# A change to a kernel

A Trainium2 kernel in raw Bass. Each change is traced through the code before it is run; then its result is given, and at the end why.

## The inputs

From the reference program:

~~~python
kernel_name = 'mk_conv_preact_d2_conv_nchw256_r2_909901'
_drawn_inputs = setup_inputs
def setup_inputs(seed: int=0):
    np.random.seed(seed)
    _w = jnp.asarray
    def _rec_inputs():
        import jax
        import jax.numpy as jnp
        _gk = jax.random.key(seed)
        x = -0.000125 + 0.9999 * jax.random.normal(jax.random.fold_in(_gk, 1), (2, 128, 128, 128), jnp.float32)
        return x
    x = _rec_inputs()
    def _L0_conv_setup():
        import jax, jax.numpy as jnp
        import numpy as np
        DIM = 128
        NUM_HEADS = 16
        WS = 8
        key = jax.random.key(seed)
        ks = jax.random.split(key, 6)
        B, C, H, W = (2, DIM, 128, 128)
        std = 1.0 / np.sqrt(C)
        x = jax.random.normal(ks[0], (B, C, H, W), dtype=jnp.float32)
        ac_w = jax.random.normal(ks[1], (C,), dtype=jnp.float32) * std
        ac_b = jax.random.normal(ks[2], (C,), dtype=jnp.float32) * 0.01
        qkv_w = jax.random.normal(ks[3], (3 * C, C), dtype=jnp.float32) * std
        proj_w = jax.random.normal(ks[4], (C, C), dtype=jnp.float32) * std
        proj_b = jax.random.normal(ks[5], (C,), dtype=jnp.float32) * 0.01
        return {'x': x, 'ac_w': ac_w, 'ac_b': ac_b, 'qkv_w': qkv_w, 'proj_w': proj_w, 'proj_b': proj_b}
    _L0_conv_all = _L0_conv_setup()
    _L0_conv_in = {k: v for k, v in _L0_conv_all.items() if k in ('ac_w', 'ac_b', 'qkv_w', 'proj_w', 'proj_b')}
    del _L0_conv_all
    def _L1_conv_setup():
        import jax, jax.numpy as jnp
        import numpy as np
        key = jax.random.key(seed)
        k1, k2, k3 = jax.random.split(key, 3)
        B, C, H, Wd = (16, 128, 56, 56)
        inp = jax.random.normal(k1, (B, C, H, Wd), dtype=jnp.float32)
        W = jax.random.normal(k2, (C, C, 3, 3), dtype=jnp.float32) / np.sqrt(C * 9)
        bias = jax.random.uniform(k3, (C, 1, 1), dtype=jnp.float32)
        return {'inp': inp, 'W': W, 'bias': bias}
    _L1_conv_all = _L1_conv_setup()
    _L1_conv_in = {k: v for k, v in _L1_conv_all.items() if k in ('W', 'bias')}
    del _L1_conv_all
    return {'x': x, 'L0_conv_ac_w': _L0_conv_in['ac_w'], 'L0_conv_ac_b': _L0_conv_in['ac_b'], 'L0_conv_qkv_w': _L0_conv_in['qkv_w'], 'L0_conv_proj_w': _L0_conv_in['proj_w'], 'L0_conv_proj_b': _L0_conv_in['proj_b'], 'L1_conv_W': _L1_conv_in['W'], 'L1_conv_bias': _L1_conv_in['bias']}
def setup_inputs(seed=0):
    import zlib
    import numpy as np
    out = dict(_drawn_inputs(seed))
    spreads = {}
    factors = {'L0_conv_ac_b': 40.345, 'L0_conv_proj_b': 5.661}
    for name, (base, spread) in spreads.items():
        noise = np.random.default_rng([zlib.crc32(name.encode()), seed]).standard_normal(out[name].shape)
        drawn = base * np.exp(spread * noise) if base else spread * noise
        out[name] = jnp.asarray(drawn.astype(out[name].dtype))
    for name, factor in factors.items():
        out[name] = (out[name] * factor).astype(out[name].dtype)
    return out
~~~

## The kernel

This version passes the check below. Parts that the changes do not touch are left out, as marked.

~~~python
from contextlib import ExitStack
import concourse.bass as bass
from concourse import mybir
F32 = mybir.dt.float32
F16 = mybir.dt.float16
ALU = mybir.AluOpType
ACT = mybir.ActivationFunctionType
AX = mybir.AxisListType
P = 128
BATCH = 2
C = 128
SIDE = 128
PIX = SIDE * SIDE
HEADS, HD, WS = 16, 8, 8
WIN = WS * WS
GROUPS, GC = 32, 4
EPS = 1e-5
UW = 8
UT = UW * WIN
UCOL = UW * WS
ACROSS = SIDE // UCOL
UNITS = PIX // UT
HR, HG, HJ = 2, 4, 2
PAIRS = UW // 2
EACH = UW // PAIRS
PARTS = 3
ROWS = HJ * HD * PARTS
HROWS = HD * PARTS
HP = HEADS // 2
VC = 4 * HD
HALF = 256
BUFS = 3
FIRST = 5
LAST = 3
G_MAX = 6.0
PAIR_MAX = 4096.0
QKV_SCALE = PAIR_MAX / (G_MAX * C)
CONV_SCALE = 256.0
TINY = 1e-12
CROWS = 8
CUNITS = SIDE // CROWS
XROWS = CROWS + 1
RING = 2 * CROWS + 2
OUTS = 2
WIDE = SIDE + 2
TAPS = 9
PLANES = 4
ROW_TAPS = 3
MATS = PLANES * ROW_TAPS
LOADS = 8
AHEAD = 8
W_AT = -4
SEAM_G = UNITS + 4
SIDE_T = 26
def build(nc, x, ac_w, ac_b, qkv_w, proj_w, proj_b, conv_w, conv_b, out):
    stackd = nc.dram_tensor("stack_scratch", [BUFS, 2, P, PARTS, UT], F16, kind="Internal").ap()
    ctx = ExitStack()
    with ctx:
        def sb(name, shape, dt=F32):
            return ctx.enter_context(nc.sbuf_tensor(name, shape, dt))
# ... lines 61 to 65 left out
        g_hi, g_lo = (g_both[:, :].bitcast(F16)[:, k * BUFS * UT:(k + 1) * BUFS * UT].rearrange("p (s t) -> p s t", s=BUFS)
                      for k in range(2))
        w_hi = sb("w_hi", [P, 3, P], F16)
        w_lo = sb("w_lo", [P, 3, P], F16)
        pw = sb("pw", [P, P])
        c_hi = sb("c_hi", [P, MATS, P], F16)
        c_lo = sb("c_lo", [P, MATS, P], F16)
        adds = sb("adds", [P, HJ, VC])
        ident = sb("ident", [P, P])
        share = sb("share", [P, P])
        vecs = sb("vecs", [P, 4])
        st = sb("st", [P, UNITS, 6])
        side_st = sb("side_st", [P, UNITS, 6])
        sc = sb("sc", [P, 24])
        cf = sb("cf", [P, 12])
# ... lines 81 to 87 left out
        def part(at, n):
            return work[:, at:at + n]
# ... lines 90 to 109 left out
        ps = ctx.enter_context(nc.psum_tensor("ps", [P, 8, 512], F32))
        S_B, ST_B, PV_B, GA, GB = 0, 2, 4, 6, 7
        M_B = PV_B + 1
        NORM, SIDE_NORM, SIDE_SC = 0, ST_B, 12
        names = {}
        def sem(name, per=1):
            s = ctx.enter_context(nc.semaphore(name))
            names[name] = (s, per)
            return s
        aff_done = sem("aff_done"); gpre_done = sem("gpre_done"); g32_done = sem("g32_done")
        g_hi_done = sem("g_hi_done"); g_lo_done = sem("g_lo_done")
        q_done = sem("q_done"); k_done = sem("k_done"); v_done = sem("v_done")
        q_hi_done = sem("q_hi_done"); q_lo_done = sem("q_lo_done")
        k_hi_done = sem("k_hi_done"); k_lo_done = sem("k_lo_done")
        v_out = sem("v_out", 4)
        q_sent = sem("q_sent", 32); k_sent = sem("k_sent", 32)
        q_in = sem("q_in", 64); k_in = sem("k_in", 32)
        s_done = sem("s_done", 4); max_done = sem("max_done", 4)
        mt_done = sem("mt_done"); m_hi_done = sem("m_hi_done"); m_lo_done = sem("m_lo_done")
        m_in = sem("m_in", 64)
        st_done = sem("st_done", 4); exp_done = sem("exp_done", 4); pv_done = sem("pv_done", 4)
# ... lines 131 to 145 left out
        COUNTED = [n for n in names if n not in (
            "w_in pool_set pe_step act_step dve_step coef_ready pads_zero "
            "amax_done diag_done scaled_done aggr_done gmean_done dev_done gvar_done log_done root_done side_read weights_done mixed_done".split()) and not n.startswith("x_in")]
        def after(eng, s, unit, k=None):
            name = next(n for n, (h, _) in names.items() if h is s)
            per = names[name][1]
            eng.wait_ge(s, unit * per + (AHEAD * per + (per if k is None else k)))
        def pixels(u):
            return (u // ACROSS) * WS, (u % ACROSS) * UCOL
        def slot(d):
            return d % BUFS
        def side_halves(i):
            if i in (-3, -1):
                return range(0, 4) if i == -3 else range(4, 6)
            if 0 <= i < SIDE_T:
                return range(6 + 26 * i // SIDE_T, 6 + 26 * (i + 1) // SIDE_T)
            return range(0)
        def side_strip(k):
            return (k + 2) % CUNITS
        block = ctx.enter_context(nc.Block())
        def iterations(b, one, late=None, at=0):
            for i in range(0 if b else -FIRST, UNITS + LAST):
                if i == at and late:
                    late()
                def live(lead):
                    d = i + lead
                    return 0 <= d < (UNITS if b or i >= UNITS else BATCH * UNITS)
                one(i, (i + b * UNITS) % BUFS, live)
        def conv_units(one):
            for t in range(CUNITS):
                one(t, t == 0, t == CUNITS - 1)
        def carries(b, t):
            return b * (CUNITS // 2 - 1) + (t - 1) // 2
        def ring_rows(t):
            at = CROWS * (t % 2)
            return slice(at + (1 if t == 0 else 2), at + RING - CROWS)
        def new_rows(t):
            return slice(0 if t == 0 else 1, XROWS)
        def column(t, s):
            return cx[:, new_rows(t), s:s + SIDE - 1:2]
        def outputs(buf, s):
            return buf.rearrange("p r (c e) -> p (r c) e", e=2)[:, :, s]
        def halves(buf):
            return buf.rearrange("p r (c e) -> p e (r c)", e=2)
        def v_heads(c, e):
            return ps[64 * e:64 * e + 64, GA, :].rearrange("p (a c k j d) -> p a c k j d", a=PAIRS, c=2, j=HJ, d=HD)[:, :, c, :, :, :]
        def v_columns(c, e, buf):
            return v_ext[64 * c:64 * c + 64, buf, e:UW:2, :, 0:HJ + 1:HJ, HD * c:HD * c + HD]
        A_SLOPE, A_OFF, A_MEAN, C_SLOPE, C_OFF, C_MINUS = 0, 1, 2, 3, 4, 5
        S_QKV, S_CONV, R_QKV, R_CONV, R_EXP, R_RES, R_MINUS, R_EPS = 0, 1, 2, 3, 4, 5, 6, 8
        @block.sync
        def _(sp):
# ... lines 198 to 208 left out
            sp.wait_ge(pool_set, 9)
            for b in range(BATCH):
                def write(which, d, md, lo, sent):
                    after(sp, lo, d)
                    to = stackd[md, which]
                    sp.dma_start(to[:, 0:2, :], qk[:, 2 * which:2 * which + 2, :]).then_inc(sent, 16)
                    sp.dma_start(to[:, 2, :], qk[:, 1 + which, :]).then_inc(sent, 16)
                def queries_in(d, md):
                    after(sp, q_sent, d)
                    after(sp, st_done, d - BUFS)
                    after(sp, q_in, d - 1)
                    q_rows = stackd[md, 0].rearrange("(r g j d) s t -> r j (d s) g t", r=HR, g=HG, j=HJ)
                    for r in range(HR):
                        for j in range(HJ):
                            at = 64 * r + HROWS * j
                            sp.dma_start(q_bd[at:at + HROWS, md, r, :, j, :], q_rows[r, j]).then_inc(q_in, 16)
                def keys_in(d, md):
                    after(sp, k_sent, d)
                    after(sp, st_done, d - BUFS)
                    after(sp, k_in, d - 1)
                    k_rows = stackd[md, 1].rearrange("(r g a) s t -> r (a s) g t", r=HR, g=HG)
                    for r in range(HR):
                        sp.dma_start(k_pl[64 * r:64 * r + ROWS, md, :, :], k_rows[r]).then_inc(k_in, 16)
                def maxima(d, md):
                    after(sp, m_lo_done, d)
                    after(sp, st_done, d - BUFS)
                    for r in range(HR):
                        for k in range(2):
                            at = 64 * r + ROWS + k
                            sp.dma_start(q_bd[at:at + 1, md, r, :, :, :].rearrange("o g j (a t) -> o (g j a) t", a=PAIRS),
                                         m_pair[32 * r:32 * r + 32, k, :]).then_inc(m_in, 16)
                def one(i, m, live):
                    n = i + b * UNITS
                    for k in side_halves(i - 1) if b == 0 else ():
                        if k % 2 and k // 2 + 2 < CUNITS:
                            side_load(k // 2 + 2)
                    if live(3):
                        queries_in(n + 3, slot(n + 3))
                        keys_in(n + 3, slot(n + 3))
                    if n != UNITS - 1:
                        onward(n, live)
                def onward(n, live):
                    if live(2):
                        maxima(n + 2, slot(n + 2))
                    if live(4):
                        after(sp, q_in, n + 1)
                        write(0, n + 4, slot(n + 4), q_lo_done, q_sent)
                        after(sp, k_in, n + 1)
                        write(1, n + 4, slot(n + 4), k_lo_done, k_sent)
                def side_load(k):
                    after(sp, side_done, k - 2)
                    row = side_strip(k) * CROWS
                    sp.dma_start(ahead[k % 2].rearrange("p (r c) -> p r c", r=CROWS),
                                 x[1, :, row:row + CROWS, :]).then_inc(side_in[k % 2], 16)
                def refill(t):
                    after(sp, out_done[t % 2], t // 2)
                    after(sp, next_in, t - 1)
                    sp.dma_start(img[:, t * CROWS:t * CROWS + CROWS, :],
                                 x[1, :, t * CROWS:t * CROWS + CROWS, :]).then_inc(next_in, 16)
# ... lines 268 to 270 left out
                else:
                    onward(UNITS - 1, lambda lead: True)
                iterations(b, one, late=(lambda: refill(CUNITS - 1)) if b else None, at=2)
                def conv_one(t, top, bottom):
                    n = t + b * CUNITS
                    more = b + 1 < BATCH
                    after(sp, cadd_done, n)
                    after(sp, out_done[n % 2], n // 2 - 1)
                    sp.dma_start(out[b, :, t * CROWS:t * CROWS + CROWS, :], img[:, t * CROWS:t * CROWS + CROWS, :]).then_inc(out_done[n % 2], 16)
                    if more and t:
                        refill(t - 1)
                conv_units(conv_one)
            for e in range(2):
                after(sp, out_done[e], BATCH * CUNITS // 2 - 1)
        @block.gpsimd
        def _(pool):
# ... lines 287 to 314 left out
            for j in range(HJ):
                for c in range(2):
                    at = 2 * HD * j + HD * c
                    g.memset(adds[64 * c:64 * c + 64, j, at:at + HD], 1.0).then_inc(pool_set, 1)
                    pool.wait_ge(pool_set, 12 + 2 * j + c)
            for b in range(BATCH):
                def quotient(d, h):
                    after(pool, quot_out, d, h + 1)
                    after(pool, proj_done, d - 1)
                    g.tensor_scalar(near[h], near[h], -2.0, None, ALU.add).then_inc(less_done, 1)
                    after(pool, less_done, d, h + 1)
                    g.tensor_tensor(o_n[:, HALF * h:HALF * h + HALF], near[h], scaled[h], ALU.mult).then_inc(o_done, 1)
                def weak_part(d):
                    after(pool, g_hi_done, d)
                    g.tensor_tensor(g_lo[:, slot(d), :], gated[:, 1, :], g_hi[:, slot(d), :], ALU.subtract).then_inc(g_lo_done, 1)
                def one(i, m, live):
                    n = i + b * UNITS
                    if live(-2):
                        quotient(n - 2, 1)
                    if live(3) and n + 3 != SEAM_G - 1:
                        weak_part(n + 3)
                    if live(-3):
# ... lines 337 to 343 left out
                def residual(t, n):
                    c = c_out[n % OUTS].rearrange("p r (c e) -> p (r c) e", e=2)
                    x1 = img[:, t * CROWS:t * CROWS + CROWS, :].rearrange("p r (c e) -> p (r c) e", e=2)
                    after(pool, sums_out, n)
                    if t + 3 < CUNITS:
                        after(pool, planes_done, n + 3, 2)
                    g.tensor_tensor(x1[:, :, 0], c[:, :, 0], x1[:, :, 0], ALU.add).then_inc(cadd_done, 1)
                    if t + 3 < CUNITS:
                        after(pool, planes_done, n + 3, 4)
                    g.tensor_tensor(x1[:, :, 1], x1[:, :, 1], c[:, :, 1], ALU.subtract).then_inc(cadd_done, 1)
                def conv_one(t, top, bottom):
                    if top and b + 1 < BATCH:
                        weak_part(SEAM_G - 1)
                    residual(t, t + b * CUNITS)
                conv_units(conv_one)
        @block.scalar
        def _(act):
# ... lines 361 to 365 left out
            def root(k, column, bank):
                act.wait_ge(gvar_done, k + 1)
                a.activation(sc[:, column + 5:column + 6], ps[:, bank + 1, 0:1], ACT.Ln, bias=ws[:, R_EPS:R_EPS + 1]).then_inc(log_done, 1)
                act.wait_ge(log_done, k + 1)
                a.activation(sc[:, column + 6:column + 7], sc[:, column + 5:column + 6], ACT.Exp, scale=-0.5).then_inc(root_done, 1)
            act.wait_ge(pe_step, 3)
            a.copy(w_hi[:, :, :], ps[:, 0, 0:3 * P].rearrange("p (t d) -> p t d", t=3)).then_inc(act_step, 1)
            act.wait_ge(pe_step, 4)
            a.copy(pw[:, :], ps[:, 1, 0:P]).then_inc(act_step, 1)
            for b in range(BATCH):
                if b == 0:
                    root(0, 0, NORM)
                def exps(d, p):
                    h = p // 2
                    after(act, st_done, d, p + 1)
                    after(act, pv_done, d - 1, 2 * h + 2)
                    a.activation(probs[h][:, p % 2, :], ps[:, ST_B:ST_B + 2, :].rearrange("p w t -> p (w t)"), ACT.Exp,
                                 scale=ws[:, R_EXP:R_EXP + 1]).then_inc(exp_done, 1)
                def guesses(d, h):
                    after(act, pv_done, d, 2 * h + 2)
                    after(act, quot_out, d - 1, h + 1)
                    a.activation(guess[h], ps[:, PV_B + h, HALF:2 * HALF], ACT.Ln).then_inc(ln_done, 1)
                    after(act, ln_done, d, h + 1)
                    a.activation(guess[h], guess[h], ACT.Exp, scale=-1.0).then_inc(guess_done, 1)
                def strong_part(d):
                    after(act, g32_done, d)
                    after(act, v_done, d - BUFS)
                    a.copy(g_hi[:, slot(d), :], gated[:, 1, :]).then_inc(g_hi_done, 1)
                def strong_keys(d):
                    after(act, k_done, d)
                    after(act, k_sent, d - 1)
                    a.copy(qk[:, 2, :], ps[:, GB, :]).then_inc(k_hi_done, 1)
                def strong_queries(d):
                    after(act, q_done, d)
                    after(act, q_sent, d - 1)
                    a.copy(qk[:, 1, :], ps[:, GA, :]).then_inc(q_hi_done, 1)
                def value_copies(d):
                    if d == 0:
                        act.wait_ge(pool_set, 10)
                    after(act, v_done, d)
                    after(act, pv_done, d - BUFS)
                    for c, e in ((0, 0), (0, 1), (1, 0), (1, 1)):
                        a.copy(v_columns(c, e, slot(d)), v_heads(c, e)).then_inc(v_out, 1)
                def strong_weights():
                    for j in range(MATS // 4):
                        act.wait_ge(pe_step, 5 + j)
                        a.copy(c_hi[:, 4 * j:4 * j + 4, :], ps[:, 2 + j, :].rearrange("p (t d) -> p t d", d=P)).then_inc(act_step, 1)
                def one(i, m, live):
                    n = i + b * UNITS
                    if live(-1):
                        exps(n - 1, 3)
# ... lines 417 to 436 left out
                    if live(1):
                        after(act, mt_done, n + 1)
                        after(act, m_in, n)
                        a.mul(m_pair[:, 0, :], ps[0:PAIRS * HEADS, M_B, 0:P], 1.0 / PAIR_MAX).then_inc(m_hi_done, 1)
                    if live(3):
                        strong_queries(n + 3)
# ... lines 443 to 447 left out
                def bases(n):
                    after(act, conv_done, n, 2)
                    after(act, cadd_done, n - OUTS)
                    for e, (col, bias) in enumerate(((R_CONV, vecs[:, 3:4]), (R_MINUS, cf[:, C_MINUS:C_MINUS + 1]))):
                        a.activation(outputs(c_out[n % OUTS], e), ps[:, PLANES * (n % 2) + 1, :], ACT.Identity,
                                     scale=ws[:, col:col + 1], bias=bias).then_inc(base_out, 1)
                def conv_one(t, top, bottom):
                    n = t + b * CUNITS
                    def normed(t, n):
                        after(act, planes_done, n - 1)
                        last = XROWS - (1 if t == CUNITS - 1 else 0)
                        r = slice(new_rows(t).start, last)
                        a.activation(cx[:, r, 1:1 + SIDE], img[:, t * CROWS + r.start:t * CROWS + r.stop, :],
                                     ACT.Identity, scale=cf[:, C_SLOPE:C_SLOPE + 1], bias=cf[:, C_OFF:C_OFF + 1]).then_inc(cx_done, 1)
                    def high(i, t, n):
                        after(act, planes_done, n, i + 1)
                        if t % 2 == 0:
                            after(act, conv_done, n - 1, i + 1)
                        elif t > 1:
                            after(act, carried, carries(b, t - 2))
                        a.copy(x_hi[:, i, ring_rows(t), :], plane[i][:, new_rows(t), :]).then_inc(x_hi_done, 1)
                    if top:
                        act.wait_ge(coef_ready, 7 + b)
                        normed(t, n)
                        for i in range(PLANES):
                            high(i, t, n)
                        normed(t + 1, n + 1)
                    if not top:
                        bases(n - 1)
                    if not bottom:
                        for i in range(PLANES):
                            high(i, t + 1, n + 1)
                    if t + 2 < CUNITS:
                        normed(t + 2, n + 2)
                    if bottom:
                        bases(n)
                conv_units(conv_one)
        @block.vector
        def _(dve):
            v = nc.vector
            chain = [0]
            def link(ins):
                chain[0] += 1
                ins.then_inc(dve_step, 1)
                dve.wait_ge(dve_step, chain[0])
            dve.wait_ge(w_in, 16 * 8)
            v.tensor_reduce(am[:, 0:1], raw_qkv, AX.XY, ALU.max, apply_absolute_value=True).then_inc(amax_done, 1)
            v.tensor_reduce(am[:, 1:2], raw_conv, AX.XY, ALU.max, apply_absolute_value=True).then_inc(amax_done, 1)
            dve.wait_ge(pe_step, 1)
            link(v.tensor_reduce(am[0:2, 2:3], ps[0:2, 0, 0:P], AX.X, ALU.max))
# ... lines 498 to 512 left out
            def weights():
                taps = [raw_conv[:, :, k:TAPS:3].rearrange("p i k -> p k i") for k in range(3)]
                link(v.tensor_scalar(raw_conv, raw_conv, ws[:, S_CONV:S_CONV + 1], None, ALU.mult))
                v.tensor_scalar(middle, taps[1], 0.5, None, ALU.mult)
                link(v.tensor_tensor(outer, taps[0], taps[2], ALU.add))
                for e, op in enumerate((ALU.add, ALU.subtract)):
                    v.scalar_tensor_tensor(out=mixed[:, e, :, :], in0=outer, scalar=0.5, in1=middle, op0=ALU.mult,
                                           op1=op).then_inc(mixed_done, 1)
            def weak_weights():
                for j in range(MATS // 4):
                    dve.wait_ge(act_step, 3 + j)
                    v.tensor_tensor(c_lo[:, 4 * j:4 * j + 4, :], ps[:, 2 + j, :].rearrange("p (t d) -> p t d", d=P),
                                    c_hi[:, 4 * j:4 * j + 4, :], ALU.subtract).then_inc(weights_done, 1)
            flat = img[:, :, :].rearrange("p r c -> p (r c)")
            for i in range(UNITS):
                if i == 2:
                    dve.wait_ge(act_step, 1)
                    link(v.tensor_tensor(w_lo[:, :, :], ps[:, 0, 0:3 * P].rearrange("p (t d) -> p t d", d=P), w_hi[:, :, :], ALU.subtract))
                dve.wait_ge(x_in[i * LOADS // UNITS], 16)
                stats = v.bn_stats(st[:, i, :], flat[:, i * UT:(i + 1) * UT])
            link(stats)
            def gather(column, stats):
                v.bn_aggr(sc[:, column:column + 2], stats[:, :, :].rearrange("p u s -> p (u s)")).then_inc(aggr_done, 1)
            def spread(k, column, bank):
                mean, var, gm, dev, t0 = (sc[:, column + j:column + j + 1] for j in (0, 1, 2, 3, 7))
                dve.wait_ge(gmean_done, k + 1)
                link(v.tensor_tensor(t0, mean, ps[:, bank, 0:1], ALU.subtract))
                v.scalar_tensor_tensor(out=dev, in0=t0, scalar=t0, in1=var, op0=ALU.mult, op1=ALU.add).then_inc(dev_done, 1)
                link(v.tensor_copy(gm, ps[:, bank, 0:1]))
                return gm
            def slope_of(k, column, gv, slope):
                r, t0, t1 = (sc[:, column + j:column + j + 1] for j in (6, 7, 8))
                dve.wait_ge(root_done, k + 1)
                link(v.tensor_tensor(t0, r, r, ALU.mult))
                link(v.scalar_tensor_tensor(out=t1, in0=gv, scalar=EPS, in1=t0, op0=ALU.add, op1=ALU.mult))
                link(v.tensor_scalar(t0, t1, -0.5, 1.5, ALU.mult, ALU.add))
                link(v.tensor_tensor(slope, r, t0, ALU.mult))
            def affine(k, column, gv):
                gm, r, t0, t1 = (sc[:, column + j:column + j + 1] for j in (2, 9, 7, 8))
                slope_of(k, column, gv, r)
                link(v.tensor_tensor(t0, r, vecs[:, 0:1], ALU.mult))
                v.tensor_copy(cf[:, A_MEAN:A_MEAN + 1], gm).then_inc(coef_ready, 1)
                link(v.scalar_tensor_tensor(out=t1, in0=t0, scalar=gm, in1=vecs[:, 1:2], op0=ALU.mult, op1=ALU.subtract))
                v.tensor_tensor(cf[:, A_SLOPE:A_SLOPE + 1], t0, r, ALU.mult).then_inc(coef_ready, 1)
                v.tensor_scalar(cf[:, A_OFF:A_OFF + 1], t1, r, -1.0, ALU.mult, ALU.mult).then_inc(coef_ready, 1)
            for b in range(BATCH):
                if b == 0:
                    gather(0, st)
# ... lines 561 to 564 left out
                def image_part(d):
                    row, col = pixels(d % UNITS)
                    if UNITS <= d < SEAM_G:
                        return ahead[row // CROWS].rearrange("p (r c) -> p r c", r=CROWS)[:, :, col:col + UCOL]
                    return img[:, row:row + WS, col:col + UCOL]
                def sloped(d):
                    if d >= SEAM_G:
                        after(dve, next_in, (d - UNITS) // ACROSS)
                    after(dve, g32_done, d - 1)
                    v.tensor_scalar(pixel_order, image_part(d), cf[:, A_SLOPE:A_SLOPE + 1], cf[:, A_OFF:A_OFF + 1],
                                    ALU.mult, ALU.add).then_inc(aff_done, 1)
                def multiplied(d):
                    after(dve, aff_done, d)
                    v.scalar_tensor_tensor(out=pixel_order, in0=image_part(d), scalar=cf[:, A_MEAN:A_MEAN + 1], in1=pixel_order,
                                           op0=ALU.subtract, op1=ALU.mult).then_inc(gpre_done, 1)
                def clamped(d):
                    after(dve, gpre_done, d)
                    after(dve, g_lo_done, d - 1)
                    v.tensor_scalar(gated[:, 1, :].rearrange("p (n y x) -> p y n x", n=UW, y=WS),
                                    gated[:, 0, :].rearrange("p (y n x) -> p y n x", n=UW, y=WS),
                                    0.0, G_MAX, ALU.max, ALU.min).then_inc(g32_done, 1)
                def weak_queries(d):
                    after(dve, q_hi_done, d)
                    v.tensor_tensor(qk[:, 0, :], ps[:, GA, :], qk[:, 1, :], ALU.subtract).then_inc(q_lo_done, 1)
                def weak_keys(d):
                    after(dve, k_hi_done, d)
                    v.tensor_tensor(qk[:, 3, :], ps[:, GB, :], qk[:, 2, :], ALU.subtract).then_inc(k_lo_done, 1)
                def scale(d, h):
                    after(dve, guess_done, d, h + 1)
                    after(dve, o_done, d - 1, h + 1)
                    v.tensor_tensor(quot[h].rearrange("p (s t) -> p s t", s=2), ps[:, PV_B + h, :].rearrange("p (s t) -> p s t", s=2),
                                    guess[h].unsqueeze(1).broadcast_to([P, 2, HALF]), ALU.mult).then_inc(quot_out, 1)
                def side_half(k):
                    after(dve, side_in[(k // 2) % 2], k // 4)
                    v.bn_stats(side_st[:, k, :], ahead[(k // 2) % 2][:, 512 * (k % 2):512 * (k % 2) + 512]).then_inc(side_done, 1)
                def row_max(d, p):
                    after(dve, s_done, d, p + 1)
                    if p == 0:
                        after(dve, mt_done, d - 1)
                    v.tensor_reduce(m_all[:, 0, :, p],
                                    ps[:, S_B:S_B + 2, :].rearrange("p r (a k) -> p (r a) k", k=WIN), AX.X,
                                    ALU.max).then_inc(max_done, 1)
                def one(i, m, live):
                    n = i + b * UNITS
                    if b == 0 and i == W_AT + 3:
                        weak_weights()
                    if live(5) and n + 5 != SEAM_G:
                        sloped(n + 5)
                    if live(1):
                        row_max(n + 1, 2)
                    if live(-1):
                        scale(n - 1, 1)
                    if n == SIDE_T:
                        spread(1, SIDE_SC, SIDE_NORM)
                    if live(1):
                        row_max(n + 1, 3)
                    if n == SIDE_T:
                        dve.wait_ge(log_done, 2)
                        link(v.tensor_copy(sc[:, SIDE_SC + 4:SIDE_SC + 5], ps[:, SIDE_NORM + 1, 0:1]))
                        v.tensor_copy(sc[:, SIDE_SC + 3:SIDE_SC + 4], sc[:, SIDE_SC + 4:SIDE_SC + 5]).then_inc(side_read, 1)
                    if live(5) and n + 5 != SEAM_G:
                        multiplied(n + 5)
                    if live(1):
                        after(dve, m_hi_done, n + 1)
                        v.scalar_tensor_tensor(out=m_pair[:, 1, :], in0=ps[0:PAIRS * HEADS, M_B, 0:P], scalar=1.0 / PAIR_MAX,
                                               in1=m_pair[:, 0, :], op0=ALU.mult, op1=ALU.subtract).then_inc(m_lo_done, 1)
                    if live(3):
                        weak_queries(n + 3)
                        weak_keys(n + 3)
                    if live(2):
                        row_max(n + 2, 0)
                    if live(-3):
                        row, col = pixels(i - 3)
                        after(dve, x1_done, n - 3)
                        v.bn_stats(st[:, i - 3, :],
                                   img[:, bass.ds(row, WS), bass.ds(col, UCOL)]).then_inc(bn_done, 1)
                    if live(5) and n + 5 != SEAM_G:
                        clamped(n + 5)
                    if live(0):
                        scale(n, 0)
                    if live(2):
                        row_max(n + 2, 1)
                    if b == 0:
                        for k in side_halves(i):
                            side_half(k)
                    if n == SIDE_T - 1:
                        after(dve, side_done, CUNITS - 1)
                        gather(SIDE_SC, side_st)
                    if n == SIDE_T:
                        affine(1, SIDE_SC, sc[:, SIDE_SC + 4:SIDE_SC + 5])
                        dve.wait_ge(coef_ready, 6)
                iterations(b, one, late=None if b else weights, at=W_AT)
                after(dve, bn_done, (b + 1) * UNITS - 1)
                slope = cf[:, C_SLOPE:C_SLOPE + 1]
                gather(0, st)
                gm = spread(2 + b, 0, NORM)
                slope_of(2 + b, 0, ps[:, NORM + 1, 0:1], slope)
                v.tensor_scalar(cf[:, C_OFF:C_OFF + 1], gm, slope, -1.0, ALU.mult, ALU.mult).then_inc(coef_ready, 1)
                dve.wait_ge(coef_ready, 7 + b)
                for side in (0, WIDE - 1):
                    v.memset(cx[:, :, side:side + 1], 0.0).then_inc(pads_zero, 1)
                v.memset(x_both[:, :, :, 0, :].rearrange("p k i c -> p (k i) c"), 0.0).then_inc(pads_zero, 1)
                dve.wait_ge(pads_zero, 4 * b + 3)
                def ends(n):
                    bank = PLANES * (n % 2)
                    after(dve, base_out, n)
                    after(dve, conv_done, n)
                    c = halves(c_out[n % OUTS])
                    v.scalar_tensor_tensor(out=c, in0=ps[:, bank:bank + PLANES:PLANES - 1, :], scalar=ws[:, R_CONV:R_CONV + 1], in1=c,
                                           op0=ALU.mult, op1=ALU.add).then_inc(ends_out, 1)
                def middle_sums(n):
                    after(dve, ends_out, n)
                    c = halves(c_out[n % OUTS])
                    v.scalar_tensor_tensor(out=c, in0=ps[:, PLANES * (n % 2) + 2, :].unsqueeze(1).broadcast_to([P, 2, 512]),
                                           scalar=ws[:, R_CONV:R_CONV + 1], in1=c, op0=ALU.mult, op1=ALU.add).then_inc(sums_out, 1)
                def sums(n):
                    ends(n)
                    middle_sums(n)
                def conv_one(t, top, bottom):
                    n = t + b * CUNITS
                    def plane_of(i, t, n):
                        after(dve, cx_done, n)
                        after(dve, x_lo_done, n - 1, i + 1)
                        if t == CUNITS - 1 and i == 0:
                            after(dve, planes_done, n - 1)
                            v.memset(cx[:, XROWS - 1, 1:1 + SIDE], 0.0).then_inc(pads_zero, 1)
                            dve.wait_ge(pads_zero, 4 * b + 4)
                        l, r, op = ((0, 2, ALU.subtract), (1, 2, ALU.add), (2, 1, ALU.subtract), (1, 3, ALU.subtract))[i]
                        v.tensor_tensor(plane[i][:, new_rows(t), :], column(t, l), column(t, r), op).then_inc(planes_done, 1)
                    def low(i, t, n):
                        after(dve, x_hi_done, n, i + 1)
                        v.tensor_tensor(x_lo[:, i, ring_rows(t), :], plane[i][:, new_rows(t), :], x_hi[:, i, ring_rows(t), :],
                                        ALU.subtract).then_inc(x_lo_done, 1)
                    def carry(n):
                        after(dve, conv_done, n - 1)
                        after(dve, x_lo_done, n)
                        flat = x_both.rearrange("p k i r c -> p (k i) (r c)")
                        w = SIDE // 2
                        v.tensor_copy(flat[:, :, 0:2 * w], flat[:, :, (RING - 2) * w:RING * w]).then_inc(carried, 1)
                    more = b + 1 < BATCH
                    if top:
                        plane_of(0, t, n)
                        plane_of(1, t, n)
                        for i in range(PLANES):
                            low(i, t, n)
                            if i < 2:
                                plane_of(i + 2, t, n)
                    if not bottom:
                        plane_of(0, t + 1, n + 1)
                        plane_of(1, t + 1, n + 1)
                    if not top:
                        ends(n - 1)
                    if t % 2 and not bottom:
                        carry(n)
                    if not bottom:
                        low(0, t + 1, n + 1)
                        plane_of(2, t + 1, n + 1)
                        low(1, t + 1, n + 1)
                        plane_of(3, t + 1, n + 1)
                    if not top:
                        middle_sums(n - 1)
                    if not bottom:
                        low(2, t + 1, n + 1)
                        low(3, t + 1, n + 1)
                    if bottom:
                        sums(n)
                    if more and t == 8:
                        sloped(SEAM_G)
                        multiplied(SEAM_G)
                        clamped(SEAM_G)
                conv_units(conv_one)
        @block.tensor
        def _(pe):
            t_ = nc.tensor
            pe.wait_ge(pool_set, 7)
            pe.wait_ge(amax_done, 2)
            t_.transpose(ps[0:2, 0, 0:P], am[:, 0:2], ident[:, :]).then_inc(pe_step, 1)
            pe.wait_ge(diag_done, 1)
            t_.matmul(ps[:, 0, 0:2], ones[:, :], am[0:2, 4:6], start=True, stop=True).then_inc(pe_step, 1)
            pe.wait_ge(scaled_done, 1)
            for k in range(3):
                mm = t_.transpose(ps[:, 0, k * P:(k + 1) * P], raw_qkv[:, k, :], ident[:, :])
            mm.then_inc(pe_step, 1)
            mm = t_.transpose(ps[:, 1, 0:P], raw_proj, ident[:, :])
            mm.then_inc(pe_step, 1)
            def turned_weights():
                pe.wait_ge(mixed_done, 2)
                for q in range(MATS):
                    i, k = divmod(q, ROW_TAPS)
                    src = mixed[:, i - 1, k, :] if i in (1, 2) else raw_conv[:, :, 3 * k + (0 if i == 0 else 2)]
                    mm = t_.transpose(ps[:, 2 + q // 4, (q % 4) * P:(q % 4 + 1) * P], src, ident[:, :])
                    if q % 4 == 3:
                        mm.then_inc(pe_step, 1)
            def norm_mean(k, column=0, bank=NORM):
                pe.wait_ge(aggr_done, k + 1)
                t_.matmul(ps[:, bank, 0:1], share[:, :], sc[:, column:column + 1], start=True, stop=True).then_inc(gmean_done, 1)
            def norm_variance(k, column=0, bank=NORM):
                pe.wait_ge(dev_done, k + 1)
                t_.matmul(ps[:, bank + 1, 0:1], share[:, :], sc[:, column + 3:column + 4], start=True, stop=True).then_inc(gvar_done, 1)
            def three(o, lhs_hi, lhs_lo, rhs_hi, rhs_lo, first=True, last=True):
                t_.matmul(o, lhs_hi, rhs_hi, start=first, stop=False)
                t_.matmul(o, lhs_lo, rhs_hi, start=False, stop=False)
                return t_.matmul(o, lhs_hi, rhs_lo, start=False, stop=last)
            pe.wait_ge(act_step, 2)
            norm_mean(0)
            norm_variance(0)
            for b in range(BATCH):
                def project(which, bank, md, event):
                    three(ps[:, bank, :], w_hi[:, which, :], w_lo[:, which, :],
                          g_hi[:, md, :], g_lo[:, md, :]).then_inc(event, 1)
                def v_rows(md):
                    r_hi, r_lo = (r[:, 2, :].rearrange("p (k c x) -> p c k x", c=2, x=HJ * HD) for r in (w_hi, w_lo))
                    for a in range(PAIRS):
                        tok = slice(a * P, a * P + P)
                        l_hi, l_lo = g_hi[:, md, tok], g_lo[:, md, tok]
                        for k, (lhs, rhs) in enumerate(((l_hi, r_hi), (l_lo, r_hi), (l_hi, r_lo))):
                            mm = t_.matmul(ps[:, GA, tok], lhs, rhs, start=(k == 0), stop=(k == 2))
                    mm.then_inc(v_done, 1)
                def scores(d, md, p):
                    after(pe, max_done, d, p)
                    for g in range(HG):
                        for j in range(HJ):
                            for w in range(EACH):
                                tok = slice((EACH * p + w) * WIN, (EACH * p + w + 1) * WIN)
                                at = g * P + j * WIN
                                for r in range(HR):
                                    rows = slice(64 * r, 64 * r + ROWS)
                                    mm = t_.matmul(ps[64 * w:64 * w + 64, S_B + r, at:at + WIN],
                                                   q_bd[rows, md, r, g, j, tok], k_pl[rows, md, g, tok],
                                                   start=True, stop=True)
                    mm.then_inc(s_done, 1)
                def scores_t(d, md, p):
                    after(pe, exp_done, d, p)
                    if d == 0 and p == 0:
                        pe.wait_ge(weights_done, MATS // 4)
                    for w in range(EACH):
                        tok = slice((EACH * p + w) * WIN, (EACH * p + w + 1) * WIN)
                        for g in range(HG):
                            a, c = g // 2, g % 2
                            mm = t_.matmul(ps[64 * c:64 * c + 64, ST_B + w, a * 256:a * 256 + 256],
                                           k_pl[:, md, g, tok], q_bd[:, md, :, g, :, tok],
                                           start=True, stop=True)
                    mm.then_inc(st_done, 1)
                def weigh(d, md, p):
                    h = p // 2
                    after(pe, exp_done, d, p + 1)
                    if p == 0:
                        after(pe, v_out, d)
                    if p % 2 == 0:
                        after(pe, quot_out, d - 1, h + 1)
                    strips = [(2 * r + a, P * r + 256 * a) for r in range(HR) for a in range(2)]
                    for w in range(EACH):
                        at = (p % 2) * P + w * WIN
                        for j in range(HJ):
                            for k, col in strips:
                                col += 512 * w + WIN * j
                                mm = t_.matmul(ps[32 * k:32 * k + 32, PV_B + h, at:at + WIN],
                                               v_ext[:, md, EACH * p + w, k, j:j + 2, :].rearrange("p s y -> p (s y)"),
                                               probs[h][:, p % 2, col:col + WIN],
                                               start=(j == 0), stop=(j == HJ - 1))
                    if p % 2:
                        for j in range(HJ):
                            for k, col in strips:
                                col += WIN * j
                                mm = t_.matmul(ps[32 * k:32 * k + 32, PV_B + h, HALF:2 * HALF], adds[:, j, :], sums_of(h, col),
                                               start=(j == 0), stop=(j == HJ - 1))
                    mm.then_inc(pv_done, 1)
                def sums_of(h, col):
                    return probs[h].rearrange("p s (w x) -> p (s w) x", w=EACH)[:, :, col:col + WIN]
                def one(i, m, live):
                    n = i + b * UNITS
                    if b and i == 0:
                        after(pe, sums_out, b * CUNITS - 2)
                    if live(-1):
                        weigh(n - 1, (m - 1) % BUFS, 3)
                    if n == SIDE_T:
                        norm_mean(1, SIDE_SC, SIDE_NORM)
                    elif live(0):
                        after(pe, m_in, n)
                        scores_t(n, m, 0)
                    if live(1):
                        scores(n + 1, (m + 1) % BUFS, 2)
                    if b and i == 0:
                        after(pe, sums_out, b * CUNITS - 1)
                    if live(2):
                        after(pe, q_lo_done, n + 2)
                        v_rows(slot(n + 2))
                    if live(3):
                        if live(-2):
                            after(pe, res_done, n - 2)
                        else:
                            after(pe, k_lo_done, n + 2)
                        after(pe, g_lo_done, n + 3)
                        project(1, GB, (m + 3) % BUFS, k_done)
                    if n == SIDE_T:
                        norm_variance(1, SIDE_SC, SIDE_NORM)
                    if live(1):
                        scores(n + 1, (m + 1) % BUFS, 3)
                    if n == SIDE_T:
                        pe.wait_ge(side_read, 1)
                        pe.wait_ge(root_done, 2)
                        after(pe, m_in, n)
                        scores_t(n, m, 0)
                    if live(0):
                        scores_t(n, m, 1)
                        weigh(n, m, 0)
                    if live(3):
                        if live(2):
                            after(pe, v_out, n + 2)
                        else:
                            after(pe, q_lo_done, n + 2)
                        project(0, GA, (m + 3) % BUFS, q_done)
                    if live(1):
                        if live(-1):
                            after(pe, quot_out, n - 1)
                        else:
                            after(pe, m_lo_done, n)
                        after(pe, max_done, n + 1)
                        t_.transpose(ps[:, M_B, 0:P], m_all[:, :, :, :].rearrange("p e h a -> p (e h a)"),
                                     ident[:, :]).then_inc(mt_done, 1)
                    if live(0):
                        scores_t(n, m, 2)
                        weigh(n, m, 1)
                    if live(2):
                        after(pe, q_in, n + 2)
                        after(pe, k_in, n + 2)
                        scores(n + 2, (m + 2) % BUFS, 0)
                    if live(0):
                        scores_t(n, m, 3)
                        if live(1):
                            after(pe, m_lo_done, n + 1)
                        weigh(n, m, 2)
                    if live(-1):
                        if live(3):
                            after(pe, k_lo_done, n + 3)
                        else:
                            after(pe, res_done, n - 2)
                        after(pe, o_done, n - 1)
                        t_.matmul(ps[:, GB, :], pw[:, :], o_n, start=True, stop=True).then_inc(proj_done, 1)
                    if live(2):
                        scores(n + 2, (m + 2) % BUFS, 1)
                iterations(b, one, late=None if b else turned_weights, at=W_AT + 2)
                norm_mean(2 + b)
                norm_variance(2 + b)
                def conv_one(t, top, bottom):
                    n = t + b * CUNITS
                    for i in range(PLANES):
                        bank = PLANES * (n % 2) + i
                        after(pe, x_lo_done, n, i + 1)
                        if i == 0 and t and t % 2 == 0:
                            after(pe, carried, carries(b, t - 1))
                        after(pe, (ends_out, base_out, sums_out, ends_out)[i], n - 2)
                        for k in range(ROW_TAPS):
                            q = i * ROW_TAPS + k
                            rows = slice(CROWS * (t % 2) + k, CROWS * (t % 2) + k + CROWS)
                            mm = three(ps[:, bank, :], c_hi[:, q, :], c_lo[:, q, :], x_hi[:, i, rows, :], x_lo[:, i, rows, :],
                                       first=(k == 0), last=(k == ROW_TAPS - 1))
                        mm.then_inc(conv_done, 1)
                conv_units(conv_one)
_INS = ["x", "L0_conv_ac_w", "L0_conv_ac_b", "L0_conv_qkv_w", "L0_conv_proj_w", "L0_conv_proj_b",
        "L1_conv_W", "L1_conv_bias"]
_OUT = ((2, 128, 128, 128), "float32")
def kernel(**inputs):
    import numpy as _np
    import concourse.bacc as _bacc
    from concourse import mybir as _mybir
    from concourse.bass_utils import run_bass_kernel_spmd as _run
    nc = _bacc.Bacc("TRN2", target_bir_lowering=False, num_devices=1)
    arrays, args = {}, []
    for name in _INS:
        a = _np.ascontiguousarray(inputs[name])
        arrays[f"in_{name}_dram"] = a
        args.append(nc.dram_tensor(f"in_{name}_dram", a.shape, _mybir.dt.from_np(a.dtype), kind="ExternalInput").ap())
    shape, dtype = _OUT
    args.append(nc.dram_tensor("out_0_dram", shape, _mybir.dt.from_np(_np.dtype(dtype)), kind="ExternalOutput").ap())
    build(nc, *args)
    r = _run(nc, [arrays], core_ids=[0])
    return r.results[0]["out_0_dram"]
~~~

## The check

Each version is built for the chip and then run in the instruction-level simulator with its race detector on. The run must end, and the outputs must be finite and agree with the reference within bounds. A version can fail by a data race, a semaphore race, a deadlock, NaN or inf, wrong values, a read of memory that it has not written, or a refusal by the build. The simulator fills memory that was never written with NaN and refuses most reads of bytes that still belong to an earlier tile. The race detector takes semaphore waits and drains, with what follows from them, as order. Queue order serves between TensorE's matmuls and transposes, except in the row-tile case below; on another engine it does not order a compute instruction's write after an earlier compute instruction's read, whatever the distance. It also counts as data races, when nothing orders them, two engines on one PSUM bank and 32-partition quadrant, reads included; two matmuls from different row tiles of one tiling mode into one bank and quadrant; and two Pool instructions in which different Q7 cores both read or both write the same 16 partitions, the cores being counted from each operand's start partition. A wait on an engine's compute instruction covers its earlier compute instructions. Most reads of SBUF or PSUM bytes last written under another tensor's name are refused, padding included.

## Change 1, to the kernel above

~~~diff
--- before.py
+++ after.py
@@ -765,9 +765,16 @@
                 t_.matmul(o, lhs_hi, rhs_hi, start=first, stop=False)
                 t_.matmul(o, lhs_lo, rhs_hi, start=False, stop=False)
                 return t_.matmul(o, lhs_hi, rhs_lo, start=False, stop=last)
+            def early_spin(times):
+                for k in range(times):
+                    t_.matmul(ps[:, M_B, P:4 * P], w_hi[:, 0, :], w_hi[:, :, :].rearrange("p t d -> p (t d)"), start=True, stop=True)
+            def late_spin(times):
+                for k in range(times):
+                    t_.matmul(ps[:, GA, :], c_hi[:, 0, :], c_hi[:, 0:4, :].rearrange("p t d -> p (t d)"), start=True, stop=True)
             pe.wait_ge(act_step, 2)
             norm_mean(0)
             norm_variance(0)
+            early_spin(18)
             for b in range(BATCH):
                 def project(which, bank, md, event):
                     three(ps[:, bank, :], w_hi[:, which, :], w_lo[:, which, :],
@@ -781,6 +788,10 @@
                             mm = t_.matmul(ps[:, GA, tok], lhs, rhs, start=(k == 0), stop=(k == 2))
                     mm.then_inc(v_done, 1)
                 def scores(d, md, p):
+                    if d == 0 and p:
+                        early_spin(5)
+                    if d == 1 and p < 2:
+                        early_spin(4)
                     after(pe, max_done, d, p)
                     for g in range(HG):
                         for j in range(HJ):
@@ -886,6 +897,8 @@
                         scores_t(n, m, 2)
                         weigh(n, m, 1)
                     if live(2):
+                        if n == -2:
+                            early_spin(24)
                         after(pe, q_in, n + 2)
                         after(pe, k_in, n + 2)
                         scores(n + 2, (m + 2) % BUFS, 0)
@@ -894,6 +907,9 @@
                         if live(1):
                             after(pe, m_lo_done, n + 1)
                         weigh(n, m, 2)
+                    if i == UNITS:
+                        after(pe, q_lo_done, min(n - 1 + LAST, BATCH * UNITS - 1))
+                        late_spin(12)
                     if live(-1):
                         if live(3):
                             after(pe, k_lo_done, n + 3)
@@ -904,8 +920,10 @@
                     if live(2):
                         scores(n + 2, (m + 2) % BUFS, 1)
                 iterations(b, one, late=None if b else turned_weights, at=W_AT + 2)
+                late_spin(16)
                 norm_mean(2 + b)
                 norm_variance(2 + b)
+                late_spin(18)
                 def conv_one(t, top, bottom):
                     n = t + b * CUNITS
                     for i in range(PLANES):
~~~

### Trace

1. The hunks, in order.
- Hunk 1 defines `early_spin`, which writes `ps[:, M_B, P:4 * P]` from `w_hi`, and `late_spin`, which writes `ps[:, GA, :]` from `c_hi`. It also calls `early_spin(18)` after `norm_variance(0)`. `M_B = PV_B + 1` is bank 5 and GA is bank 6. No semaphore is incremented.
- Hunk 2, in `scores`: five spins for unit 0 with p = 1, 2, 3, and four for unit 1 with p = 0, 1. All come before `after(pe, max_done, d, p)`.
- Hunk 3: 24 early spins at n = -2, before the waits on q_in and k_in.
- Hunk 4: at `i == UNITS`, a wait on `q_lo_done` and then 12 late spins.
- Hunk 5: 16 late spins after the iterations and 18 after the norm matmuls.

2. Operands. The early spin's stationary operand is `w_hi[:, 0, :]`, 128x128 fp16. Its moving operand has 3 x 128 = 384 columns, and the output P:4P is 384 fp32 columns inside one bank. The late spin moves 4 x 128 = 512 columns into 512 outputs, exactly one bank. Both are legal. `w_hi` is written by the ACT copy that raises act_step to 1, and PE has `pe.wait_ge(act_step, 2)` ahead of the first spin, so it is written. `c_hi` is complete before `weights_done` reaches 3, since each weak part waits on its ACT copy; PE waits for that in `scores_t(0, ., 0)`, long before i = 32. Closed.

3. Does `early_spin(18)` meet anyone in bank 5? At that point the weights and norm use banks 0 and 1, and `turned_weights` later uses `2 + q // 4`, which is banks 2 to 4. Bank 5 has its first other user in the transpose of `m_all`. Closed.

4. Trips of PE's `one` in batch 0, from i = -5.
- n = -2: live(2) is d = 0, so the 24 spins run, then `scores(0, ., 0)`, then `scores(0, ., 1)` with 5 spins. live(1) is d = -1, so no transpose has been issued. Bank 5 has no other engine's access.
- n = -1: `scores(0, ., 2)` and `scores(0, ., 3)`, 5 spins each. Bank 5 is still untouched by ACT and DVE, because their first reads wait on mt_done for unit 0, which comes later in this same trip. These spins are ordered against those reads: the transpose follows them on PE and mt_done covers PE's earlier instructions. Closed.

5. The rest of n = -1. live(1) is true, so PE issues `t_.transpose(ps[:, M_B, 0:P], ...)`, which raises mt_done for unit 0. This releases ACT: `after(act, mt_done, n + 1)` and then `a.mul(m_pair[:, 0, :], ps[0:PAIRS * HEADS, M_B, 0:P], ...)`. That is a read of bank 5 on partitions 0 to 63. DVE follows after m_hi_done with its `scalar_tensor_tensor` on the same bank and partitions, raising m_lo_done.
 PE's next code: live(0) is d = -1, false, so `scores_t(n, m, 2)` and `weigh` are skipped. live(2) is d = 1, true. `n == -2` is false. Then come `after(pe, q_in, 1)`, `after(pe, k_in, 1)`, and `scores(1, ., 0)`, whose first action is `early_spin(4)`. It writes bank 5 on all 128 partitions. Is this write ordered after the ACT and DVE reads?

6. Candidate orders. The only waits between transpose and spin are q_in and k_in for unit 1. On SP these DMAs are issued in trip n = -2 by `queries_in(n + 3)` and `keys_in(n + 3)`, with waits on q_sent(1), k_sent(1), st_done(-2), and q_in(0), k_in(0). `onward`, with `maxima(0)` and its `after(sp, m_lo_done, d)`, comes after both in that trip. So the arrival of unit 1's q_in and k_in does not depend on m_lo_done(0).
 Through q_sent(1): that DMA was issued in SP trip n = -3 after q_lo_done(1), which DVE raises in its trip n = -2, before `m_lo` of unit 0 in trip -1. No order comes from there either. k_sent(1) goes the same way.

7. Could the `max_done` wait close it? `after(pe, max_done, 1, 0)` stands after the spins in `scores`, and it is satisfied by `row_max(0, 3)`, which precedes DVE's m_lo read and was already awaited by the transpose. For `scores(1, ., 1)`, the wait on `row_max(1, 0)` would follow m_lo(0) on DVE, but its spins are also placed before it. Nothing closes the spin of `scores(1, ., 0)`.
 The unchanged code shows which guard bank 5 needs: `after(pe, m_lo_done, n + 1)` before `weigh(n, m, 2)`. In trip -1 that line sits under live(0), later and skipped.

8. Do disjoint columns excuse it? The reads use columns 0 to 127 and the spins 128 to 511. The Trainium skill's PSUM page puts collision at bank and quadrant, so TensorE writing while ScalarE or VectorE reads other columns of one bank still collides. Quadrants 0 and 1 are shared. The check counts exactly that as a data race, and no wait orders the pair on any schedule.

9. Late spins at i = 32, batch 0: n = 32 and the wait is for `min(34, 63)` = 34. At n = 31 PE issued `v_rows(33)`, then `project(0, GA, ...)` for unit 34 after v_out(33). weak_queries(34) is the last reader of GA, so bank 6 is free. In batch 1, n = 64: the wait is 63; `v_rows(63)` at n = 61 came after that projection, but its ACT readers are covered by `after(pe, v_out, d)` in `weigh(63, ., 0)` at n = 63. Closed.

10. Hunk 5: bank 6 next belongs to strip 1's plane 2, whose chain begins with start=True on the same queue. norm reads use banks 0 and 1. Batch 0's strip sums from bank 6 were awaited at `b and i == 0`. Closed.

11. Weighing: one fault, met early, in trip n = -1. The four spins of `scores(1, ., 0)` write bank 5 while ACT's and DVE's reads of the transposed maxima have no order against them. The spun columns hold nothing needed then, so a race report is expected rather than wrong values or a hang. The forecast is a data race on PSUM bank 5.

Verdict before the run: it fails with a data race (chance of passing: 4 in 100).

### Result

The version failed with a data race.

~~~text
PsumBankConflict: PSUM bank conflict (core 0): Activation READ(ps) and the earlier PE WRITE(ps) both use PSUM bank 5, partitions 0-31, and nothing orders them: the earlier instruction is PE instruction #252 and engine Activation is only synchronized with PE instructions through #248.
Prior Instruction I-9749 :  PE Matmult out=[dt.float32@ps_set+2688:[[4096, 128], [1, 384]]] in=[dt.float16@w_hi_set:[[384, 128], [1, 384]], dt.float16@w_hi_set:[[384, 128], [1, 128]]] start_tensor_calc=True stop_tensor_calc=True tile_size=(128, 128) tile_position=(0, 0) 
Current Instruction I-3100 : ACT Activation wait:S[m_in]>=512 out=[dt.float16@m_pair_set:[[256, 64], [1, 128]]] in=[dt.float32@ps_set+2560:[[4096, 64], [1, 128]], 0, 0.000244140625, 0] func=ActivationFunctionType.Identity  update:S[m_hi_done]++1
~~~

## Trying a fix

Step 5 found it: with `m_in` at 512, ACT's read is the `a.mul` for unit 0; #249 to #252 are the `early_spin(4)` of `scores(1, ., 0)`. The spins of `scores(1, ., 1)` need `m_lo_done` for unit 0 too.

~~~diff
--- before.py
+++ after.py
@@ -792,4 +792,5 @@
                         early_spin(5)
                     if d == 1 and p < 2:
+                        after(pe, m_lo_done, d - 1)
                         early_spin(4)
                     after(pe, max_done, d, p)
~~~

DVE raises `m_lo_done` after its own bank 5 read, and it waited on `m_hi_done` first, so one wait orders both readers before both groups of spins. A deadlock is the new risk: PE now stops in trip -1. The transpose, `v_rows(1)` and both projections of unit 2 are already issued by then, and DVE's subtraction precedes `row_max(1, 0)`, so nothing printed depends on PE's later work. ACT's left-out lines and the unreached late spins leave some doubt. Chance of passing: 90 in 100.

The patched version passed the check.

The patched version passed; it was not run on a chip. The patch cures the fault: both groups of unit 1's spins now follow both bank 5 reads. The wait at p = 1 is already met by the one at p = 0. Given up is the overlap of both groups, and of the score matmuls between them, with those reads. The message numbers only #248 and #252; counting the matmuls and transposes of the printed PE code makes unit 0's `m_all` transpose #248 and the four spins #249 to #252. The printed code shows no other place to mend.

## Why change 1 failed

The rule comes from the check, and the Trainium skill's PSUM page agrees: two engines on one bank and 32-partition quadrant need an order, even at different columns.

A chip would be exposed: colliding reads mostly return wrong data, here the row maxima, if the accesses overlap.

Before the change, the next bank 5 write was unit 1's transpose, behind `after(pe, m_lo_done, n)` at n = 0; for later units, `weigh(n, m, 2)`, behind `after(pe, m_lo_done, n + 1)`.

The trace in hindsight. The forecast before the first run was right, and for the right cause. Steps 5 to 8 decided it: they place the spins of `scores(1, ., 0)` after the transpose and show that q_in, k_in and max_done leave the reads unordered. Recounted, these hold.

The patched version leaves the late spins and the other early spins as they were, and it passes. That agrees with steps 3, 4, 9 and 10 in the simulator, though no run tested those hunks alone.

To carry over. When filler matmuls are added that write a shared PSUM bank, find every other-engine access to that bank in a 32-partition quadrant that the filler writes, and see that waits order each one before or after the filler; unused columns of the bank give no protection.
